# A change to a kernel

A Trainium2 kernel in raw Bass. Each change is traced through the code before it is run; then its result is given, and at the end why.

## The inputs

From the reference program:

~~~python
kernel_name = 'mk_gnn_preln_d4_gnn_r32_a3d53d'
~~~

The reference program's inputs, by name, type and shape:

~~~text
x: float32 [3125, 16]
src: int32 [103125]
dst: int32 [103125]
edge_attr_4: float32 [103125, 4]
edge_attr_8: float32 [103125, 8]
L0_gnn_fe_W1: float32 [32, 9]
L0_gnn_fe_b1: float32 [9]
L0_gnn_fe_W2: float32 [9, 9]
L0_gnn_fe_b2: float32 [9]
L0_gnn_fe_W3: float32 [9, 9]
L0_gnn_fe_b3: float32 [9]
L0_gnn_fx_W1: float32 [25, 9]
L0_gnn_fx_b1: float32 [9]
L0_gnn_fx_W2: float32 [9, 9]
L0_gnn_fx_b2: float32 [9]
L0_gnn_fx_W3: float32 [9, 16]
L0_gnn_fx_b3: float32 [16]
L1_gnn_enet_w: float32 [256, 4]
L1_gnn_enet_b: float32 [256]
L1_gnn_root: float32 [16, 16]
L1_gnn_bias: float32 [16]
L1_gnn_gamma: float32 [16]
L1_gnn_beta: float32 [16]
L2_gnn_kernel: float32 [8, 256]
L2_gnn_bias: float32 [256]
L3_gnn_W_tp: float32 [16, 16, 16]
L3_gnn_weight: float32 [16, 16]
L3_gnn_bias: float32 [16]
~~~

## The kernel

This version passes the check below. Parts that the changes do not touch are left out, as marked.

~~~python
import concourse.bass as bass
from concourse import mybir
from contextlib import ExitStack
def gnn_program(
    nc: bass.Bass,
    x_in, src_in, dst_in, ea4_in, ea8_in,
    fe_W1, fe_b1, fe_W2, fe_b2, fe_W3, fe_b3,
    fx_W1, fx_b1, fx_W2, fx_b2, fx_W3, fx_b3,
    enet_w, enet_b, root, c_bias, gamma, beta,
    k2_w, k2_b, w_tp, w_out, b_out,
    out,
):
# ... lines 13 to 16 left out
    N, F = x_in.shape
    E = src_in.shape[0]
    HID = fe_W2.shape[0]
    ROWS, BLOCKS = 114, 28
# ... lines 21 to 25 left out
    T = 816
    NG = T // GT
    EC = GT * 128
    FULL = E // EC
    REST_P = (E - FULL * EC) // GT
    REST_T = (E - FULL * EC) % GT
    WIN = 128
# ... lines 33 to 41 left out
    K1, K2 = ea4_in.shape[1] + 1, ea8_in.shape[1] + 1
    ROUNDS = 3
    DENSE_PER_ROUND = 6
    assert N <= WIDTH < PAD_NODE - WIN and E <= 128 * T and REST_T and NG % 2 == 0
# ... lines 46 to 55 left out
    with ctx:
# ... lines 57 to 69 left out
        ea8 = sb("ea8", [128, T, K2 - 1])
# ... lines 71 to 86 left out
        first_f = sb("first_f", [1, NG])
        first_i = sb("first_i", [1, NG], i32)
        first_b = sb("first_b", [128, NG])
# ... lines 90 to 96 left out
        ident = sb("ident", [128, 128])
# ... lines 98 to 112 left out
        bd_y2 = sb("bd_y2", [128, GT, K2 * F])
# ... lines 114 to 121 left out
        S = sb("S", [ROWS, BLOCKS, F])
# ... lines 123 to 149 left out
        tT = [sb(f"tT{b}", [128, 128]) for b in range(2)]
        zr = [sb(f"zr{b}", [128, GT, HID]) for b in range(2)]
        yw = sb("yw", [128, GT, K2, F])
        iota_i = yw[:, :, :, :].rearrange("p t k o -> p (t k o)")[:, 0:SPAN4].bitcast(i32)
        msg = [sb(f"msg{b}", [128, GT, F]) for b in range(2)]
        parts = [sb(f"parts{b}", [128, GT, 2 * F + 1], fp16) for b in range(2)]
        spread = [sb(f"spread{b}", [128, GT, 128], fp16) for b in range(2)]
        spread7 = [oh[1][b][:, :, :].rearrange("p c e -> p (c e)")[:, 0:GT * 2 * Q7 * F]
                   .rearrange("p (t s q f) -> p t s q f", t=GT, s=2, f=F) for b in range(2)]
        win = [sb(f"win{b}", [128, 2 * F], fp16) for b in range(2)]
        P9 = 2 * F - 2 * HID
        ohm = [sb(f"ohm{b}", [128, GT, SPAN4], fp16) for b in range(2)]
# ... lines 162 to 167 stand in the diff
        s_w = sem("weights_loaded")
        s_iota = sem("iota_made")
        s_const = sem("constants_made")
        s_tab0 = sem("tables_cleared")
        s_lohi = sem("lo_hi_made")
        s_loht = sem("lo_hi_transposed")
        s_stage = sem("lo_hi_staged")
# ... lines 175 to 199 left out
        s_red = sem("gather_banks_read")
        s_in = sem("edge_input_made")
        s_tr = sem("edge_input_transposed")
        s_tc = sem("transposed_copied")
        s_z = sem("z_made")
        s_y = sem("y_banks_full")
        s_yr = sem("y_banks_read")
# ... lines 207 to 236 left out
        def skewed(eng, stages):
            top = max(lag for lag, _ in stages)
            for s in range(PRO):
                for lag, stage_of in stages:
                    if s - lag >= 0:
                        stage_of(s - lag, (s - lag) % 2)
            with eng.Fori(0, (NG - PRO) // 2) as i:
                for h in range(2):
                    for lag, stage_of in stages:
                        stage_of(i * 2 + (PRO + h - lag), (h - lag) % 2)
            for s in range(NG, NG + top):
                for lag, stage_of in stages:
                    if s - lag < NG:
                        stage_of(s - lag, (s - lag) % 2)
        def wait_reuse(eng, sm, base, g, per, back=2):
            if isinstance(g, int) and g < back:
                if isinstance(base, int) and base > 0:
                    eng.wait_ge(sm, base * per)
            else:
                eng.wait_ge(sm, (base + g - back + 1) * per)
# ... lines 257 to 264 left out
        L1_BASE, L2_BASE, L3_BASE = ROUNDS * NG, (ROUNDS + 1) * NG, (ROUNDS + 2) * NG
        Y2_BASE = 2 * NG
        s_w_all = [0]
        @block.sync
        def _(eng):
            eng.wait_ge(s_idx0, 2)
            def load_edges(t, src, sm):
                at, rest = FULL * EC, FULL * EC + REST_P * GT
                k = "k" if len(src.shape) == 2 else ""
                eng.dma_start(t[:, 0:FULL * GT].rearrange("p (g t) -> p g t", t=GT) if not k else
                              t[:, 0:FULL * GT, :].rearrange("p (g t) k -> p g (t k)", t=GT),
                              src[0:at].rearrange("(g p t) -> p g t", p=128, t=GT) if not k else
                              src[0:at, :].rearrange("(g p t) k -> p g (t k)", p=128, t=GT)).then_inc(sm, 16)
                if k:
                    eng.dma_start(t[0:REST_P, FULL * GT:FULL * GT + GT, :],
                                  src[at:rest, :].rearrange("(p t) k -> p t k", t=GT)).then_inc(sm, 16)
                    eng.dma_start(t[REST_P:REST_P + 1, FULL * GT:FULL * GT + REST_T, :],
                                  src[rest:E, :].rearrange("(p t) k -> p t k", p=1)).then_inc(sm, 16)
                else:
                    eng.dma_start(t[0:REST_P, FULL * GT:FULL * GT + GT],
                                  src[at:rest].rearrange("(p t) -> p t", t=GT)).then_inc(sm, 16)
                    eng.dma_start(t[REST_P:REST_P + 1, FULL * GT:FULL * GT + REST_T],
                                  src[rest:E].rearrange("(p t) -> p t", p=1)).then_inc(sm, 16)
            for t, src in zip(idx_i, (dst_in, src_in)):
                load_edges(t, src, s_idx)
            eng.wait_ge(s_w0, 1)
            def load(dst, src):
                eng.dma_start(dst, src).then_inc(s_w, 16)
# ... lines 293 to 298 left out
            for j in range(7):
                at = slice(16 * j, 16 * j + F)
                hid = slice(16 * j, 16 * j + HID)
                load(bd_ab[at, j, 0:HID], fe_W1[0:F, :])
                load(bd_ab[at, j, HID:2 * HID], fe_W1[F:2 * F, :])
                load(bd_m[hid, j, :], fe_W3)
                load(bd_x1[at, j, :], fx_W1[0:F, :])
# ... lines 306 to 308 left out
                load(bd_root[at, j, :], root)
                load(bd_out[at, j, :], w_out)
            for t in range(GT):
                load(bd_e[HID * t:HID * (t + 1), t, :], fe_W2)
                load(bd_e[GT * HID:GT * HID + 1, t, :], fe_b2.rearrange("(z n) -> z n", z=1))
                at = slice(16 * t, 16 * t + F)
                load(bd_y1[at, t, 0:(K1 - 1) * F], enet_w)
                load(bd_y1[at, t, (K1 - 1) * F:K1 * F], enet_b)
                load(bd_y2[at, t, 0:(K2 - 1) * F], k2_w)
                load(bd_y2[at, t, (K2 - 1) * F:K2 * F], k2_b)
            load(wt[:, :, :], w_tp.rearrange("(h p) w -> p h w", p=128))
            for t, src in ((ea4, ea4_in), (ea8, ea8_in)):
                load_edges(t, src, s_w)
# ... lines 322 to 333 left out
            def wide(base, slot, side, skip=0):
                n, w = GT - skip, (GT - skip) * 128
                def load_group(g, b):
                    wait_reuse(eng, s_oh[slot], base, g, 1)
                    lo = lo_dram[side][bass.ds(g * GT + skip, n), :].rearrange("(z a) p -> z (a p)", z=1)
                    hi = hi_dram[side][bass.ds(g * GT + skip, n), :].rearrange("(z a) p -> z (a p)", z=1)
                    eng.dma_start(bc[slot][b][0:ROWS, 0:w], lo.broadcast_to([ROWS, w])).then_inc(s_bc[slot][b], 16)
                    eng.dma_start(bc[slot][b][ROWS:128, 0:w],
                                  hi.broadcast_to([128 - ROWS, w])).then_inc(s_bc[slot][b], 16)
                return load_group
            def windowed(base):
                def load_group(g, b):
                    wait_reuse(eng, s_oh[0], base, g, 1)
                    at = rel_dram[bass.ds(g * GT, GT), :].rearrange("(z a) p -> z (a p)", z=1)
                    eng.dma_start(bc[0][b][:, :], at.broadcast_to([128, EC])).then_inc(s_bc[0][b], 16)
# ... lines 349 to 377 left out
        def _(eng):
# ... lines 379 to 383 left out
            eng.memset(ident[:, :], 0.0).then_inc(s_g, 1)
            eng.wait_ge(s_g, 1)
            eng.affine_select(out=ident[:, :], in_=ident[:, :], compare_op=ALU.not_equal, fill=1.0, base=0,
# ... lines 387 to 404 left out
            def spreads(base, sbase, mask, nq, two_f):
                def spread_group(g, b):
                    eng.wait_ge(s_lo, base + g + 1)
                    wait_reuse(eng, s_sc, base, g, 1)
                    p0 = 2 * F - two_f
                    out_ap = spread[b][:, :, 0:nq * two_f].rearrange("p t (q c) -> p t q c", c=two_f)
                    eng.tensor_tensor(
                        out_ap,
                        parts[b][:, :, p0:2 * F].unsqueeze(2).broadcast_to([128, GT, nq, two_f]),
                        mask[:, bass.ds(g * GT, GT), :].unsqueeze(3).broadcast_to([128, GT, nq, two_f]),
                        ALU.mult).then_inc(s_sp, 1)
                skewed(eng, [(0, spread_group)])
            eng.wait_ge(s_mx, 1)
            eng.partition_all_reduce(aall[:, :], amax[:, :], 128, bass.bass_isa.ReduceOp.absmax).then_inc(s_ma, 1)
            def spreads7(base):
# ... lines 420 to 429 left out
                skewed(eng, [(0, spread_group)])
            def fetches(base, tab, dst, used):
# ... lines 432 to 441 left out
                skewed(eng, [(0, fetch_group)])
            def main(windows):
                if windows:
                    eng.wait_ge(s_srci, 1)
                    with eng.Fori(0, ROUNDS) as r:
                        eng.wait_ge(s_tw, r * 16 + 16)
                        fetches(r * NG, tabB_dram, g1, s_xr)
                    eng.wait_ge(s_tw, (ROUNDS + 1) * 16)
                    fetches(L1_BASE, tabH_dram, gx, s_tr)
                else:
                    with eng.Fori(0, ROUNDS) as r:
                        spreads(r * NG, r * NG, q7d, Q7, 2 * HID)
                    spreads(L1_BASE, L1_BASE, q4d, Q4, 2 * F)
                if windows:
                    spreads7(L2_BASE)
                    spreads7(L3_BASE)
                else:
                    spreads(L2_BASE, L2_BASE, q4s, Q4, 2 * F)
# ... lines 460 to 466 left out
        def _(eng):
            eng.wait_ge(s_const, 2)
            eng.wait_ge(s_first, 1)
            eng.matmul(bank[4][:, 0:NG], ones[0:1, :], first_f[:, :], start=True, stop=True).then_inc(s_fb, 1)
            def turn_array(a, src):
# ... lines 472 to 474 left out
                for c in range(7):
                    w = min(128, T - 128 * c)
                    dst = bank[2 * (a % 2) + c // 4][0:w, (c % 4) * 128:(c % 4 + 1) * 128]
                    mm = eng.transpose(dst, src[:, 128 * c:128 * c + w], ident[:, :])
# ... lines 479 to 482 left out
            eng.matmul(bank[5][0:1, 0:1], bad[:, 1:2], ones[:, 0:1], start=True, stop=True).then_inc(s_fb, 1)
            turn_array(1, lo_f)
            turn_array(2, hi_f)
            def count_group(g, b):
                eng.wait_ge(s_coh, g + 1)
                for t in range(GT):
                    mm = eng.matmul(acc[1][:, 0:BLOCKS], ohm[b][:, t, 0:128], ohm[b][:, t, 128:128 + BLOCKS],
                                    start=isinstance(g, int) and g == 0 and t == 0,
                                    stop=isinstance(g, int) and g == NG - 1 and t == GT - 1)
                mm.then_inc(s_cmm, 1)
            count = [(1, count_group)]
            def dense(n, dense_in, w, spare=0):
                eng.wait_ge(s_di, n + (1 + spare))
                for k in range(4):
                    mm = eng.transpose(bank[0][0:112, k * ROWS:(k + 1) * ROWS],
                                       dense_in[:, 7 * k:7 * k + 7, :].rearrange("p j f -> p (j f)"),
                                       ident[0:ROWS, 0:ROWS])
# ... lines 500 to 502 left out
                for k in range(4):
                    mm = eng.matmul(bank[1][0:ROWS, k * o:(k + 1) * o], dT[0:112, k * ROWS:(k + 1) * ROWS],
                                    w[:, :, :].rearrange("p j o -> p (j o)"), start=True, stop=True)
                mm.then_inc(s_dm, 1)
            def sums(n, nq, two_f, blocks):
                eng.wait_ge(s_ae, n + 1)
                for jj in range(blocks):
                    mm = eng.transpose(bank[2 + jj // 4][0:ROWS, (jj % 4) * nq * two_f:(jj % 4 + 1) * nq * two_f],
                                       accs[0:nq * two_f, jj * ROWS:(jj + 1) * ROWS],
                                       ident[0:nq * two_f, 0:nq * two_f])
                mm.then_inc(s_at, 1)
            def gathers(base, tabs, per_bank, slots, sbase, banks=(0, 1, 2, 3)):
                f = tabs[0].shape[3]
                inc = 4 // len(banks)
                views = [t[:, :, :, :].rearrange("p k (h c) f -> p k c h f", c=2) for t in tabs]
                def gather_group(g, b):
                    for n, k in enumerate(banks):
                        at = n // 2 if len(tabs) == 2 else 0
                        slot = slots[at]
                        if n % 2 == 0:
                            eng.wait_ge(s_oh[slot], sbase + g + 1)
                        if isinstance(g, int) and g == 0:
                            if k == 0 and isinstance(base, int):
                                eng.wait_ge(s_red, base * 4)
                        else:
                            eng.wait_ge(s_red, (base + g) * 4 + (inc * (n + 1) - 4))
                        for t in range(per_bank):
                            tile = (n * per_bank + t) % GT
                            for c in range(2):
                                for p in range(2):
                                    mm = eng.matmul(bank[k][:, t * HI * f:(t + 1) * HI * f],
                                                    oh[slot][b][:, c, tile * 128:(tile + 1) * 128],
                                                    views[at][:, p, c, :, :],
# ... lines 536 to 538 left out
            def rest_gathers(base, tab, per_bank, banks_of):
                f = tab.shape[3]
                view = tab[:, :, :, :].rearrange("p k (h c) f -> p k c h f", c=2)
                def gather_group(g, b):
                    eng.wait_ge(s_oh[1], base + g + 1)
                    wait_reuse(eng, s_red, base, g, 4)
                    for n, k in enumerate(banks_of(b)):
                        for t in range(per_bank):
                            at = n * per_bank + t
                            for c in range(2):
                                for p in range(2):
                                    mm = eng.matmul(bank[k][:, t * HI * f:(t + 1) * HI * f],
                                                    oh[1][b][:, c, at * 128:(at + 1) * 128], view[:, p, c, :, :],
# ... lines 552 to 563 stand in the diff
            def window_gathers(xbase, f):
                def gather_group(g, b):
                    eng.wait_ge(s_wc, xbase + g + 1)
                    eng.wait_ge(s_oh[0], xbase + g + 1)
                    for t in range(GT):
                        for p in range(2):
                            mm = eng.matmul(bank[b][:, t * f:(t + 1) * f], oh[0][b][:, 0, t * 128:(t + 1) * 128],
                                            win[b][:, p * f:(p + 1) * f], start=p == 0, stop=p == 1)
                    mm.then_inc(s_xg, 1)
                return gather_group
# ... lines 574 to 583 left out
            def window_table(k, tab, f):
                for c in range(4):
                    for jj in range(7):
                        src = by_block(tab)[0:ROWS, 7 * c + jj, :, :].rearrange("p k f -> p (k f)")
                        mm = eng.transpose(bank[c][0:2 * f, jj * 57:(jj + 1) * 57].bitcast(fp16), src,
                                           ident16b[0:ROWS, 0:ROWS])
                    mm.then_inc(s_tt, 1)
            def window_sums(done, m):
                eng.wait_ge(s_ac, done)
                per = 512 // m
                for j in range(BLOCKS):
                    mm = eng.matmul(bank[2 + j // per][0:ROWS, (j % per) * m:(j % per + 1) * m],
                                    sums_w[0:m, j * ROWS:(j + 1) * ROWS], ident[0:m, 0:m], start=True, stop=True)
                mm.then_inc(s_at, 1)
            def scatters(base, sbase, m, span):
                def scatter_group(g, b):
                    eng.wait_ge(s_om, base + g + 1)
                    eng.wait_ge(s_sp, sbase + g + 1)
                    first = isinstance(g, int) and g == 0
                    last = isinstance(g, int) and g == NG - 1
                    for t in range(GT):
                        for a in range(-(-span // SPAN7)):
                            lo, hi = a * SPAN7, min(span, (a + 1) * SPAN7)
                            mm = eng.matmul(acc[a][0:m, 0:hi - lo], spread[b][:, t, 0:m], ohm[b][:, t, lo:hi],
# ... lines 608 to 610 left out
            def scatters7(base, sbase):
                def scatter_group(g, b):
                    eng.wait_ge(s_om, base + g + 1)
                    eng.wait_ge(s_sp, sbase + g + 1)
                    first = isinstance(g, int) and g == 0
                    last = isinstance(g, int) and g == NG - 1
                    for t in range(GT):
                        for p in range(2):
                            mm = eng.matmul(acc[p][0:Q7 * F, 0:SPAN7],
                                            spread7[b][:, t, p, :, :].rearrange("p q f -> p (q f)"),
                                            ohm[b][:, t, 0:SPAN7],
                                            start=first and t == 0, stop=last and t == GT - 1)
                    mm.then_inc(s_sc, 1)
                return scatter_group
            def sums7(n):
                eng.wait_ge(s_ae, n + 1)
                for p in range(2):
                    for j in range(BLOCKS // Q7):
                        mm = eng.transpose(bank[2 + p][0:ROWS, j * Q7 * F:(j + 1) * Q7 * F],
# ... lines 630 to 642 stand in the diff
            def y_read(ybase, n):
                def free(g):
                    if ybase or not (isinstance(g, int) and g == 0):
                        eng.wait_ge(s_yr, g * n + ybase)
                return free
            def z_of(base):
                def z_group(g, b):
                    eng.wait_ge(s_tc, base + g + 1)
                    wait_reuse(eng, s_hi, base, g, 1)
                    k = GT * HID
                    eng.matmul(ybank[b][:, 0:k], tT[b][0:k + 1, :],
# ... lines 654 to 668 stand in the diff
            nd = ROUNDS * DENSE_PER_ROUND
            turn16 = lambda b: gx[b][:, :, :].rearrange("p t f -> p (t f)")
            def main(windows):
                if not windows:
                    turn_array(3, lo_f)
                    turn_array(4, hi_f)
                    skewed(eng, count)
                eng.wait_ge(s_w, s_w_all[0])
                with eng.Fori(0, ROUNDS) as r:
                    d = r * DENSE_PER_ROUND
                    base = r * NG
                    dense(d, Hn, bd_ab)
                    eng.wait_ge(s_rx, r * 2 + 1)
                    eng.transpose(bank[2][0:1, 0:128], amax[:, 0:1], ident[:, :]).then_inc(s_rt, 1)
                    eng.wait_ge(s_rx, r * 2 + 2)
                    eng.matmul(bank[2][:, 128:129], ones[0:1, :], top1[:, :], start=True,
                               stop=True).then_inc(s_rt, 1)
                    eng.wait_ge(s_tab, r + 1)
                    middle = (turns(base, GT * HID + 1, lambda b: h1[b][:, :], s_in, 1, z_read(base)), z_of(base))
                    if windows:
                        window_table(r, tabA, HID)
                        skewed(eng, [(0, window_turns(r + 1, s_xr, base, 1, 2 * HID)),
                                     (0, rest_gathers(base, tabB, 4, lambda b: (2 + b,))),
                                     (0, window_gathers(base, HID)), (1, middle[0]),
                                     (3, window_scatters(base, P9, 2 * HID + 1)), (1, middle[1])])
                        window_sums((r + 1) * NG, 2 * HID + 1)
                    else:
                        skewed(eng, [(0, gathers(base, (tabA, tabB), 4, (0, 1), base)), (1, middle[0]),
                                     (3, scatters(base, base, Q7 * 2 * HID, SPAN7)), (1, middle[1])])
# ... lines 698 to 703 left out
                eng.wait_ge(s_tab, ROUNDS + 1)
                skewed(eng, [(0, rest_gathers(L1_BASE, tabH, 2, lambda b: (2 * b, 2 * b + 1)) if windows else
                              gathers(L1_BASE, (tabH,), 2, (0,), L1_BASE)),
                             (1, turns(L1_BASE, 128, turn16, s_red, 4, y_read(0, 2), windows)),
                             (3, window_scatters(L1_BASE, 0, 2 * F) if windows else
                              scatters(L1_BASE, L1_BASE, Q4 * 2 * F, SPAN4)),
                             (1, y_of(L1_BASE, 0, bd_y1, K1, 4))])
                if windows:
                    window_sums(L1_BASE + NG, 2 * F)
                else:
                    sums(ROUNDS, Q4, 2 * F, BLOCKS // Q4)
                dense(nd, Hn, bd_root, 1)
                for k in range(2):
                    eng.wait_ge(s_bn, k + 1)
# ... lines 718 to 731 stand in the diff
                eng.wait_ge(s_tab, ROUNDS + 3)
                if windows:
                    window_table(ROUNDS + 1, tabH, F)
                    skewed(eng, [(0, window_turns(ROUNDS + 2, s_red, L3_BASE, 4, 2 * F)),
                                 (1, window_gathers(L2_BASE, F)),
                                 (3, scatters7(L3_BASE, NG))])
                    sums7(1)
                else:
                    skewed(eng, [(0, gathers(L3_BASE, (tabH,), 2, (0,), L3_BASE)),
                                 (3, scatters(L3_BASE, L3_BASE, Q4 * 2 * F, SPAN4))])
                    sums(ROUNDS + 2, Q4, 2 * F, BLOCKS // Q4)
# ... lines 743 to 749 left out
            for k in range(HI + 1):
                if k < HI:
                    if k >= 2:
                        eng.wait_ge(s_oc, k - 1)
                    for c in range(4):
                        mm = eng.transpose(bank[k % 2][:, c * ROWS:(c + 1) * ROWS],
                                           of[:, 2 * k + c // 2, (c % 2) * 128:(c % 2 + 1) * 128],
                                           ident[0:ROWS, 0:ROWS])
                    mm.then_inc(s_ot, 1)
                if k >= 1:
                    eng.wait_ge(s_oc, k)
                    for c in range(2):
                        j = 2 * (k - 1) + c
                        for half in range(2):
                            at = (2 * c + half) * ROWS
                            mm = eng.matmul(bank[4][0:ROWS, j * F:(j + 1) * F], (dT, accs)[(k - 1) % 2][:, at:at + ROWS],
# ... lines 766 to 769 left out
        def _(eng):
            def stage_array(a):
                for h in range(2):
# ... lines 773 to 776 left out
                    copied = eng.activation(stage[0:rows, a % 2, 512 * h:512 * h + w],
                                            bank[2 * (a % 2) + h][0:rows, 0:w], ACT.Copy)
                    if h:
                        copied = eng.activation(stage[0:T - 768, a % 2, 768:896],
                                                bank[2 * (a % 2) + h][0:T - 768, 256:384], ACT.Copy)
# ... lines 782 to 784 left out
            def dense(n):
                eng.wait_ge(s_dt, n + 1)
                eng.activation(dT[0:112, 0:4 * ROWS], bank[0][0:112, 0:4 * ROWS], ACT.Copy).then_inc(s_dc, 1)
            def sums(n, done, m, span):
                eng.wait_ge(s_sc, done)
                if span == SPAN7:
                    eng.activation(accs[0:m, 0:span], acc[0][0:m, 0:span], ACT.Copy).then_inc(s_ae, 1)
                else:
                    eng.activation(accs[0:m, 0:SPAN7], acc[0][0:m, 0:SPAN7], ACT.Copy)
                    eng.activation(accs[0:m, SPAN7:span], acc[1][0:m, 0:span - SPAN7], ACT.Copy).then_inc(s_ae, 1)
            def sums7(done):
                eng.wait_ge(s_sc, done)
                eng.activation(accs[0:Q7 * F, 0:SPAN7], acc[0][0:Q7 * F, 0:SPAN7], ACT.Copy)
                eng.activation(accs[0:Q7 * F, SPAN7:2 * SPAN7], acc[1][0:Q7 * F, 0:SPAN7],
                               ACT.Copy).then_inc(s_ae, 1)
# ... lines 800 to 810 stand in the diff
                    eng.wait_ge(s_z, base + g + 1)
                    used(g)
                    z = ybank[b][:, 0:GT * HID].rearrange("p (t f) -> p t f", f=HID)
# ... lines 814 to 820 stand in the diff
                        at = g * n + c
                        eng.wait_ge(s_y, at + (ybase + 1))
                        if not (isinstance(g, int) and g == 0):
# ... lines 824 to 830 stand in the diff
            def hi_parts(src, ready, rbase, per, scale, used):
                def hi_group(g, b):
                    eng.wait_ge(ready, (rbase + g + 1) * per)
                    used(g)
                    eng.activation(parts[b][:, :, 0:F], src[b][:, :, :], ACT.Copy, scale=scale).then_inc(s_hi, 1)
                return hi_group
            def window_copies(xbase, two_f):
                def copy_group(g, b):
                    eng.wait_ge(s_wt, xbase + g + 1)
                    wait_reuse(eng, s_xg, xbase, g, 1)
                    eng.activation(win[b][:, 0:two_f], bank[b][:, 0:two_f], ACT.Copy).then_inc(s_wc, 1)
                return copy_group
            def gathered_copies(xbase, base, reader):
                def copy_group(g, b):
                    eng.wait_ge(s_xg, xbase + g + 1)
                    wait_reuse(eng, reader, base, g, 1)
                    eng.activation(gx[b][:, :, :], bank[b][:, 0:GT * F].rearrange("p (t f) -> p t f", f=F),
                                   ACT.Copy).then_inc(s_red, 4)
                return copy_group
            def window_table(k, two_f):
                for c in range(4):
                    eng.wait_ge(s_tt, 4 * k + (c + 1))
                    eng.activation(tab_w[0:two_f, 7 * c * ROWS:7 * (c + 1) * ROWS],
                                   bank[c][0:two_f, 0:7 * ROWS // 2].bitcast(fp16), ACT.Copy).then_inc(s_td, 1)
            def store_table(k, tab, src):
                eng.wait_ge(s_tf, k + 1)
                view = tab.rearrange("(j r) f -> r j f", r=ROWS)
                eng.dma_start(view, src).then_inc(s_tw, 16)
            def used_by(sm, base):
                return lambda g: wait_reuse(eng, sm, base, g, 1)
            nd = ROUNDS * DENSE_PER_ROUND
            def main(windows):
# ... lines 863 to 866 left out
                with eng.Fori(0, ROUNDS) as r:
                    base = r * NG
                    dense(r * DENSE_PER_ROUND)
                    turn = turned(base, GT * HID + 1, s_z, base, 1)
                    if windows:
                        store_table(r, tabB_dram, AB[:, :, HID:2 * HID])
                        window_table(r, 2 * HID)
                        skewed(eng, [(0, window_copies(base, 2 * HID)), (1, turn),
                                     (1, z_parts(base, used_by(s_sc, base)))])
                    else:
                        skewed(eng, [(0, turn), (0, z_parts(base, used_by(s_sp, base)))])
                        sums(r, (r + 1) * NG, Q7 * 2 * HID, SPAN7)
# ... lines 879 to 881 left out
                if windows:
                    store_table(ROUNDS, tabH_dram, V[:, :, :])
                skewed(eng, [(0, turned(L1_BASE, 128, s_y, 0, 2)), (0, y_bias(0, K1, 4)),
                             (0, hi_parts(msg, s_msg, 0, 1, sc[:, 4:5],
                                          used_by(s_sc if windows else s_sp, L1_BASE)))])
                if not windows:
                    sums(ROUNDS, L1_BASE + NG, 128, SPAN4)
                dense(nd)
# ... lines 890 to 901 stand in the diff
                    sums7(L2_BASE + NG)
                else:
                    sums(ROUNDS + 1, L2_BASE + NG, 128, SPAN4)
                root_of(4, st2[:, :])
                hi = hi_parts(gx, s_red, L3_BASE, 4, 1.0, used_by(s_sp, sbase + NG))
                if windows:
                    window_table(ROUNDS + 1, 2 * F)
                    skewed(eng, [(0, window_copies(L2_BASE, 2 * F)), (1, gathered_copies(L2_BASE, L3_BASE, s_lo)),
                                 (1, hi)])
                else:
                    skewed(eng, [(0, hi)])
                if windows:
                    sums7(L3_BASE + NG)
                else:
                    sums(ROUNDS + 2, L3_BASE + NG, 128, SPAN4)
# ... lines 917 to 921 left out
            for k in range(HI):
# ... lines 923 to 925 left out
                eng.activation((dT, accs)[k % 2][:, 0:4 * ROWS], bank[k % 2][:, 0:4 * ROWS], ACT.Copy).then_inc(s_oc, 1)
            dense(nd + 1)
        @block.vector
        def _(eng):
# ... lines 930 to 939 left out
            for t in (bd_ab, bd_m, bd_x1, bd_m1, bd_2, bd_3, bd_root, bd_out, bd_e, bd_y1, bd_y2, X, U, V, S):
                eng.memset(t[:, :, :], 0.0)
            for t in (ea4, ea8):
# ... lines 943 to 972 left out
            link(eng.tensor_copy(first_b[:, :], bank[4][:, 0:NG]))
            grouped = lambda v: v.rearrange("p (g t) -> p g t", t=GT)
            eng.tensor_tensor(grouped(rel[:, :]), grouped(idx_f[0]),
                              first_b[:, :].unsqueeze(2).broadcast_to([128, NG, GT]),
# ... lines 977 to 983 left out
            link(eng.tensor_scalar(bad1[:, :], bank[5][0:1, 0:1], 0.5, None, ALU.is_lt))
# ... lines 985 to 995 left out
            def destinations():
# ... lines 997 to 1005 left out
                skewed(eng, [(0, count_group)])
                eng.wait_ge(s_cmm, NG)
# ... lines 1008 to 1012 left out
            for c, t in ((0, bd_e), (1, bd_y1), (2, bd_y2), (3, ea4), (4, ea8)):
# ... lines 1014 to 1018 left out
            def power(at, src, top, more=1.0):
                s, inv = sc[:, at:at + 1], sc[:, at + 1:at + 2]
                link(eng.tensor_scalar(inv, src, 2.0 ** -60, None, ALU.max))
# ... lines 1022 to 1025 left out
            for at, w, e, k in ((4, 1, 3, K1), (6, 2, 4, K2)):
# ... lines 1027 to 1029 left out
                power(at, wmax[:, e:e + 1], PART_TOP, 1.0 / H_SCALE)
# ... lines 1031 to 1043 left out
            def table(tab, src, scale, to_turn=False):
                hi, lo = [by_block(tab)[0:ROWS, :, k, :] if to_turn else tab[0:ROWS, k, :, :] for k in range(2)]
                link(eng.tensor_scalar(hi, src, scale, None, ALU.mult))
                return eng.scalar_tensor_tensor(lo, src, scale, hi, ALU.mult, ALU.subtract)
            def onehots(base, slot, reader, rbase, per, w=EC):
                def onehot_group(g, b):
                    eng.wait_ge(s_bc[slot][b], (base + g + (2 - b)) * 16)
                    wait_reuse(eng, reader, rbase, g, per)
# ... lines 1052 to 1063 left out
            def select(k, dst, per, f):
                view = bank[k][:, 0:per * HI * f].rearrange("p (t h f) -> p t f h", h=HI, f=f)
                return eng.tensor_reduce(dst, view, AX.X, ALU.max)
            def select9(base, windows):
                def select_group(g, b):
                    if windows:
                        eng.wait_ge(s_gat, (base + g + 1) * 4)
                        select(2 + b, g1[b][:, ND:GT, :], NP, HID).then_inc(s_red, 4)
                        eng.wait_ge(s_red, (base + g + 1) * 4)
                        eng.wait_ge(s_gd[b], (base + g + (2 - b)) * (8 * ND))
                        eng.wait_ge(s_xg, base + g + 1)
                        eng.tensor_tensor(gs[:, :, :], bank[b][:, 0:GT * HID].rearrange("p (t f) -> p t f", f=HID),
                                          g1[b][:, :, :], ALU.add).then_inc(s_xr, 1)
                        eng.wait_ge(s_xr, base + g + 1)
                    else:
                        for k in range(4):
                            eng.wait_ge(s_gat, (base + g) * 4 + (k + 1))
                            select(k, (g0, g1[0])[k // 2][:, (k % 2) * 4:(k % 2) * 4 + 4, :], 4, HID).then_inc(s_red, 1)
                        eng.wait_ge(s_red, (base + g) * 4 + 4)
                        eng.tensor_tensor(gs[:, :, :], g0[:, :, :], g1[0][:, :, :], ALU.add).then_inc(s_gs, 1)
                        eng.wait_ge(s_gs, base + g + 1)
                    wait_reuse(eng, s_tr, base, g, 1)
                    eng.tensor_scalar(h1[b][:, 0:GT * HID], gs[:, :, :].rearrange("p t f -> p (t f)"), 0.0,
                                      sc[:, 1:2], ALU.max, ALU.mult).then_inc(s_in, 1)
                return select_group
            def select16(base, reader, windows=False):
                def select_group(g, b):
                    wait_reuse(eng, reader, base, g, 1)
                    for k in range(2 if windows else 4):
                        n = 2 if windows else 1
                        eng.wait_ge(s_gat, (base + g) * 4 + n * (k + 1))
# ... lines 1095 to 1107 stand in the diff
                    eng.wait_ge(s_yr, g * n + (n + ybase))
                    eng.tensor_reduce(msg[b][:, :, :], yw[:, :, 0:k, :].rearrange("p t k o -> p t o k"), AX.X,
                                      ALU.add).then_inc(s_msg, 1)
                return message_group
            def low9(base):
                def low_group(g, b):
                    eng.wait_ge(s_hi, base + g + 1)
                    eng.tensor_tensor(parts[b][:, :, P9 + HID:2 * F], zr[b][:, :, :], parts[b][:, :, P9:P9 + HID],
                                      ALU.subtract).then_inc(s_lo, 1)
                return low_group
            def low16(base, src, scale):
                def low_group(g, b):
                    eng.wait_ge(s_hi, base + g + 1)
                    eng.scalar_tensor_tensor(parts[b][:, :, F:2 * F], src[b][:, :, :], scale,
# ... lines 1122 to 1131 left out
            def window_sum(base, m):
                def sum_group(g, b):
                    start = start_of(eng, g)
                    if not (isinstance(g, int) and g == 0):
                        eng.wait_ge(s_ac, base + g)
                    eng.wait_ge(s_sc, base + g + 1)
                    to = sums_w[0:m, bass.ds(start, WIN)]
                    eng.tensor_tensor(to, acc[b][0:m, 0:WIN], to, ALU.add).then_inc(s_ac, 1)
                return sum_group
            def window_sums(m, f, p0, inv):
                per = 512 // m
                for k in range(0, BLOCKS, per):
                    n = min(per, BLOCKS - k)
                    d = bank[2 + k // per][0:ROWS, 0:n * m].rearrange("p (j f) -> p j f", f=m)
# ... lines 1146 to 1152 left out
            def sums(nq, f, inv):
                blocks = BLOCKS // nq
                to = S[:, :, :].rearrange("p (q j) f -> p j q f", j=blocks)
                tmp = W[:, :, :].rearrange("p (q j) f -> p j q f", j=blocks)
                for k in range(0, blocks, 4):
                    n = min(4, blocks - k)
                    d = bank[2 + k // 4][0:ROWS, 0:n * nq * 2 * f].rearrange("p (j q s f) -> p j q s f", q=nq,
# ... lines 1160 to 1163 left out
                    for j in range(n):
                        ins = eng.scalar_tensor_tensor(to[:, k + j, :, 0:f], d[:, j, :, 1, :], inv,
                                                       tmp[:, k + j, :, 0:f], ALU.mult, ALU.add)
                return ins
            def sums7(inv):
                to = S[:, :, :].rearrange("p (q j) f -> p j q f", j=BLOCKS // Q7)
                tmp = W[:, :, :].rearrange("p (j q) f -> p j q f", q=Q7)
                hi, lo = [bank[2 + p][0:ROWS, 0:BLOCKS * F].rearrange("p (j q f) -> p j q f", q=Q7, f=F)
                          for p in range(2)]
                link(eng.tensor_scalar(tmp, hi, inv, None, ALU.mult))
                for j in range(BLOCKS // Q7):
                    ins = eng.scalar_tensor_tensor(to[:, j, :, :], lo[:, j, :, :], inv, tmp[:, j, :, :],
                                                   ALU.mult, ALU.add)
                return ins
            def made(f):
                return bank[1][0:ROWS, 0:BLOCKS * f].rearrange("p (j f) -> p j f", f=f)
            prologue = chained[0]
            def main(windows):
# ... lines 1182 to 1193 left out
                with eng.Fori(0, ROUNDS) as r:
# ... lines 1195 to 1203 left out
                    eng.tensor_reduce(top1[:, :], bank[2][0:1, 0:128], AX.X, ALU.max).then_inc(s_rx, 1)
                    eng.wait_ge(s_rt, r * 2 + 2)
                    power(0, bank[2][:, 128:129], TABLE_TOP)
# ... lines 1207 to 1215 left out
                    base = r * NG
                    src_side = onehots(base, 1, s_gat, base, 4, NP * 128 if windows else EC)
                    if windows:
                        link(eng.memset(sums_w, 0.0))
                        skewed(eng, [(0, window_onehots(base)), (0, src_side), (1, select9(base, True)),
# ... lines 1221 to 1225 left out
                    else:
                        skewed(eng, [(0, onehots(base, 0, s_gat, base, 4)), (0, src_side),
# ... lines 1228 to 1246 left out
                chained[0] = before + ROUNDS * LINKS
                chain_base[0] = 0
                nd = ROUNDS * DENSE_PER_ROUND
# ... lines 1250 to 1256 left out
                stages = [(0, onehots(L1_BASE, 1 if windows else 0, s_gat, L1_BASE, 4, NP * 128 if windows else EC)),
                          (2, message(L1_BASE, 0, 0, ea4, K1, 4)), (1, select16(L1_BASE, s_tr, windows)),
                          (2, low16(L1_BASE, msg, sc[:, 4:5]))]
                if windows:
                    link(eng.memset(sums_w, 0.0))
                    skewed(eng, stages + [(2, onehot_m(L1_BASE, rel, WIN)), (4, window_sum(L1_BASE, 2 * F))])
                    eng.wait_ge(s_at, ROUNDS + 1)
                    link(window_sums(2 * F, F, 0, sc[0:ROWS, 5:6]))
                else:
                    skewed(eng, stages + [(2, onehot_m(L1_BASE, m4d, SPAN4))])
                    eng.wait_ge(s_at, ROUNDS + 1)
# ... lines 1268 to 1273 left out
                for k in range(2):
# ... lines 1275 to 1279 left out
                    ins = eng.tensor_scalar(cm[:, :], bank[1][0:ROWS, 0:F], 1.0 / N, None, ALU.mult)
# ... lines 1281 to 1286 left out
                eng.wait_ge(s_std, norms[0])
                link(eng.reciprocal(cm[:, :], cm[:, :]))
                link(eng.tensor_tensor(cm[:, :], cm[:, :], bias["g"][:, :], ALU.mult))
                link(eng.tensor_tensor(W[:, :, :], W[:, :, :], bcf(cm), ALU.mult))
                link(eng.tensor_tensor(W[:, :, :], W[:, :, :], bcf(bias["be"]), ALU.add))
                link(eng.scalar_tensor_tensor(W[:, :, :], W[:, :, :], 0.01, W[:, :, :], ALU.mult, ALU.max))
                link(eng.tensor_tensor(X[:, :, :], X[:, :, :], W[:, :, :], ALU.add))
                link(norm())
# ... lines 1295 to 1301 stand in the diff
                                 (2, message(L2_BASE, Y2_BASE, NG, ea8, K2, 2)),
                                 (1, select16(L2_BASE, s_tr)), (2, low16(L2_BASE, msg, sc[:, 6:7])),
                                 (2, onehot_m(L2_BASE, m4s, SPAN4))])
                eng.wait_ge(s_at, ROUNDS + 2)
                link(sums7(sc[0:ROWS, 7:8]) if windows else sums(Q4, F, sc[0:ROWS, 7:8]))
                link(eng.tensor_tensor(X[:, :, :], X[:, :, :], S[:, :, :], ALU.add))
                link(norm())
                table(tabH, Hn[:, :, :], H_SCALE, windows).then_inc(s_tab, 1)
                if windows:
                    skewed(eng, [(0, window_onehots(L2_BASE)), (2, low16(L3_BASE, gx, 1.0)),
                                 (2, onehot_m(L3_BASE, ms, SPAN7))])
                else:
                    skewed(eng, [(0, onehots(L3_BASE, 0, s_gat, L3_BASE, 4)), (1, select16(L3_BASE, s_lo)),
                                 (2, low16(L3_BASE, gx, 1.0)), (2, onehot_m(L3_BASE, m4s, SPAN4))])
                eng.wait_ge(s_at, ROUNDS + 3)
# ... lines 1317 to 1322 left out
                eng.tensor_copy(U[:, :, :], bank[4][0:ROWS, 0:BLOCKS * F].rearrange("p (j f) -> p j f", f=F)) \
# ... lines 1324 to 1332 left out
def kernel(**a):
# ... lines 1334 to 1340 left out
    arrays = [g("x"), g("src"), g("dst"), g("edge_attr_4"), g("edge_attr_8")]
# ... lines 1342 to 1359 left out
~~~

## The check

Each version is built for the chip and then run in the instruction-level simulator with its race detector on. The run must end, and the outputs must be finite and agree with the reference within bounds. A version can fail by a data race, a semaphore race, a deadlock, NaN or inf, wrong values, a read of memory that it has not written, or a refusal by the build. The simulator fills memory that was never written with NaN and refuses most reads of bytes that still belong to an earlier tile. The race detector takes semaphore waits and drains, with what follows from them, as order. Queue order serves between TensorE's matmuls and transposes, except in the row-tile case below; on another engine it does not order a compute instruction's write after an earlier compute instruction's read, whatever the distance. It also counts as data races, when nothing orders them, two engines on one PSUM bank and 32-partition quadrant, reads included; two matmuls from different row tiles of one tiling mode into one bank and quadrant; and two Pool instructions in which different Q7 cores both read or both write the same 16 partitions, the cores being counted from each operand's start partition. A wait on an engine's compute instruction covers its earlier compute instructions. Most reads of SBUF or PSUM bytes last written under another tensor's name are refused, padding included.

## Change 1, to the kernel above

~~~diff
--- before.py
+++ after.py
@@ -162,6 +162,7 @@
         bank = [ctx.enter_context(nc.psum_tensor(f"bank{i}", [128, 512], fp32)) for i in range(8)]
         acc = bank[4:6]
         ybank = bank[6:8]
+        ybank4 = bank[2:4] + bank[6:8]
         s_idx = sem("idx_loaded")
         s_idx0 = sem("idx_padded")
         s_w0 = sem("weights_cleared")
@@ -552,12 +553,14 @@
                                                     start=(c == 0 and p == 0), stop=(c == 1 and p == 1))
                         mm.then_inc(s_gat, 4 * per_bank // NP)
                 return gather_group
-            def window_turns(table_done, free, fbase, per, two_f):
+            def window_turns(table_done, free, fbase, per, two_f, turned=False):
                 def window_group(g, b):
                     start = start_of(eng, g)
                     if isinstance(g, int) and g == 0:
                         eng.wait_ge(s_td, table_done * 4)
                     wait_reuse(eng, free, fbase, g, per)
+                    if turned:
+                        wait_reuse(eng, s_tc, fbase, g, 1)
                     eng.matmul(bank[b][:, 0:two_f], tab_w[0:two_f, bass.ds(start, WIN)],
                                ident16b[0:two_f, 0:two_f], start=True, stop=True).then_inc(s_wt, 1)
                 return window_group
@@ -630,13 +633,13 @@
                                            accs[0:Q7 * F, p * SPAN7 + j * ROWS:p * SPAN7 + (j + 1) * ROWS],
                                            ident[0:Q7 * F, 0:Q7 * F])
                 mm.then_inc(s_at, 1)
-            def turns(base, cols, src, ready, per, bank_free, fetched=False):
+            def turns(base, cols, src, ready, per, bank_free, fetched=False, to=ybank):
                 def turn_group(g, b):
                     eng.wait_ge(ready, (base + g + 1) * per)
                     if fetched:
                         eng.wait_ge(s_gd[b], (base + g + (2 - b)) * (8 * ND))
                     bank_free(g)
-                    eng.transpose(ybank[b][0:cols, 384:512], src(b), ident[:, :]).then_inc(s_tr, 1)
+                    eng.transpose(to[b][0:cols, 384:512], src(b), ident[:, :]).then_inc(s_tr, 1)
                 return turn_group
             def z_read(base):
                 return lambda g: wait_reuse(eng, s_hi, base, g, 1)
@@ -654,15 +657,18 @@
                                bd_e[0:k + 1, :, :].rearrange("p t o -> p (t o)"),
                                start=True, stop=True).then_inc(s_z, 1)
                 return z_group
-            def y_of(base, ybase, w, k, per):
+            def y_of(base, ybase, w, k, per, to=ybank):
                 def y_group(g, b):
                     eng.wait_ge(s_tc, base + g + 1)
                     n = GT // per
                     for c in range(n):
                         at = g * n + c
-                        if c >= 2:
-                            eng.wait_ge(s_yr, at + (ybase - 1))
-                        eng.matmul(ybank[c % 2][:, 0:per * k * F], tT[b][:, :],
+                        if len(to) == 2:
+                            if c >= 2:
+                                eng.wait_ge(s_yr, at + (ybase - 1))
+                        elif ybase or not (isinstance(g, int) and g == 0):
+                            eng.wait_ge(s_yr, at + (ybase - 3))
+                        eng.matmul(to[c % len(to)][:, 0:per * k * F], tT[b][:, :],
                                    w[:, c * per:(c + 1) * per, :].rearrange("p t o -> p (t o)"),
                                    start=True, stop=True).then_inc(s_y, 1)
                 return y_group
@@ -718,14 +724,16 @@
                     eng.matmul(bank[1][0:ROWS, 0:F], ones[0:ROWS, 0:ROWS], cs[:, :], start=True,
                                stop=True).then_inc(s_bm, 1)
                 eng.wait_ge(s_tab, ROUNDS + 2)
-                middle = (turns(L2_BASE, 128, turn16, s_red, 4, y_read(Y2_BASE, 4)),
-                          y_of(L2_BASE, Y2_BASE, bd_y2, K2, 2))
-                if windows:
+                if windows:
+                    middle = (turns(L2_BASE, 128, turn16, s_red, 4, lambda g: None, False, bank[0:2]),
+                              y_of(L2_BASE, Y2_BASE, bd_y2, K2, 2, ybank4))
                     window_table(ROUNDS, tabH, F)
-                    skewed(eng, [(2, middle[0]), (0, window_turns(ROUNDS + 1, s_red, L2_BASE, 4, 2 * F)),
+                    skewed(eng, [(2, middle[0]), (0, window_turns(ROUNDS + 1, s_red, L2_BASE, 4, 2 * F, True)),
                                  (1, window_gathers(L1_BASE, F)), (2, middle[1]), (4, scatters7(L2_BASE, 0))])
                     sums7(0)
                 else:
+                    middle = (turns(L2_BASE, 128, turn16, s_red, 4, y_read(Y2_BASE, 4)),
+                              y_of(L2_BASE, Y2_BASE, bd_y2, K2, 2))
                     skewed(eng, [(0, gathers(L2_BASE, (tabH,), 2, (0,), L2_BASE)), (1, middle[0]),
                                  (3, scatters(L2_BASE, L2_BASE, Q4 * 2 * F, SPAN4)), (1, middle[1])])
                     sums(ROUNDS + 1, Q4, 2 * F, BLOCKS // Q4)
@@ -800,11 +808,11 @@
             def root_of(n, view):
                 eng.wait_ge(s_var, n + 1)
                 eng.activation(view, view, ACT.Sqrt, bias=eps_t[0:ROWS, :], scale=1.0).then_inc(s_std, 1)
-            def turned(base, cols, reader, rbase, per):
+            def turned(base, cols, reader, rbase, per, src=ybank):
                 def copy_group(g, b):
                     eng.wait_ge(s_tr, base + g + 1)
                     wait_reuse(eng, reader, rbase, g, per)
-                    eng.activation(tT[b][0:cols, :], ybank[b][0:cols, 384:512], ACT.Copy).then_inc(s_tc, 1)
+                    eng.activation(tT[b][0:cols, :], src[b][0:cols, 384:512], ACT.Copy).then_inc(s_tc, 1)
                 return copy_group
             def z_parts(base, used):
                 def parts_group(g, b):
@@ -814,7 +822,7 @@
                     eng.activation(zr[b][:, :, :], z, ACT.Relu, scale=sc[:, 2:3])
                     eng.activation(parts[b][:, :, P9:P9 + HID], z, ACT.Relu, scale=sc[:, 2:3]).then_inc(s_hi, 1)
                 return parts_group
-            def y_bias(ybase, k, per):
+            def y_bias(ybase, k, per, banks=ybank):
                 def bias_group(g, b):
                     n = GT // per
                     for c in range(n):
@@ -824,7 +832,7 @@
                             eng.wait_ge(s_msg, g + (ybase // 2))
                         elif ybase:
                             eng.wait_ge(s_msg, ybase // 2)
-                        y = ybank[c % 2][:, 0:per * k * F].rearrange("p (t k o) -> p t k o", k=k, o=F)
+                        y = banks[c % len(banks)][:, 0:per * k * F].rearrange("p (t k o) -> p t k o", k=k, o=F)
                         eng.activation(yw[:, c * per:(c + 1) * per, k - 1, :], y[:, :, k - 1, :],
                                        ACT.Copy).then_inc(s_yb, 1)
                 return bias_group
@@ -890,12 +898,12 @@
                 root_of(2, cm[:, :])
                 root_of(3, st2[:, :])
                 sbase = 0 if windows else L2_BASE
-                turn = turned(L2_BASE, 128, s_y, Y2_BASE // 4, 4)
+                turn = turned(L2_BASE, 128, s_y, Y2_BASE // 4, 4, bank[0:2] if windows else ybank)
                 hi = hi_parts(msg, s_msg, NG, 1, sc[:, 6:7], used_by(s_sp, sbase))
                 if windows:
                     window_table(ROUNDS, 2 * F)
                     skewed(eng, [(0, window_copies(L1_BASE, 2 * F)), (1, gathered_copies(L1_BASE, L2_BASE, s_tr)),
-                                 (2, turn), (2, y_bias(Y2_BASE, K2, 2)), (2, hi)])
+                                 (2, turn), (2, y_bias(Y2_BASE, K2, 2, ybank4)), (2, hi)])
                 else:
                     skewed(eng, [(0, turn), (0, y_bias(Y2_BASE, K2, 2)), (0, hi)])
                 if windows:
@@ -1095,13 +1103,13 @@
                         at = (ND if windows else 0) + 2 * k
                         select((2 * b if windows else 0) + k, gx[b][:, at:at + 2, :], 2, F).then_inc(s_red, n)
                 return select_group
-            def message(base, ybase, mbase, ea, k, per):
+            def message(base, ybase, mbase, ea, k, per, banks=ybank):
                 def message_group(g, b):
                     n = GT // per
                     wait_reuse(eng, s_hi, base, g, 1)
                     for c in range(n):
                         eng.wait_ge(s_yb, g * n + (c + ybase + 1))
-                        y = ybank[c % 2][:, 0:per * k * F].rearrange("p (t k o) -> p t k o", k=k, o=F)
+                        y = banks[c % len(banks)][:, 0:per * k * F].rearrange("p (t k o) -> p t k o", k=k, o=F)
                         e = ea[:, bass.ds(g * GT + c * per, per), :].unsqueeze(3)
                         eng.tensor_tensor(yw[:, c * per:(c + 1) * per, 0:k - 1, :], y[:, :, 0:k - 1, :],
                                           e.broadcast_to([128, per, k - 1, F]), ALU.mult).then_inc(s_yr, 1)
@@ -1295,7 +1303,7 @@
                 table(tabH, Hn[:, :, :], H_SCALE, windows).then_inc(s_tab, 1)
                 if windows:
                     skewed(eng, [(0, window_onehots(L1_BASE)), (4, low16(L2_BASE, msg, sc[:, 6:7])),
-                                 (3, message(L2_BASE, Y2_BASE, NG, ea8, K2, 2)),
+                                 (3, message(L2_BASE, Y2_BASE, NG, ea8, K2, 2, ybank4)),
                                  (3, onehot_m(L2_BASE, ms, SPAN7))])
                 else:
                     skewed(eng, [(0, onehots(L2_BASE, 0, s_gat, L2_BASE, 4)),
~~~

### Trace

1. The diff, hunk by hunk.
 - `ybank4 = bank[2:4] + bank[6:8]` names banks 2, 3, 6, 7.
 - `window_turns` gains `turned`, which adds a `wait_reuse` on s_tc before the matmul into bank[b].
 - `turns` gains `to`, the destination of the transpose, columns 384:512.
 - `y_of` gains `to`; with four banks each y matmul waits on s_yr four matmuls back.
 - PE round L2, windows side: turns go to banks 0 and 1, y goes to `ybank4`, and window_turns gets True. The other side keeps its old arguments.
 - `turned` gains `src`, and `y_bias` gains `banks`, both on the scalar engine.
 - The scalar L2 call passes bank[0:2] and `ybank4`.
 - `message` gains `banks`, and the vector L2 call passes `ybank4`.

2. Operands of the new accesses. The transpose is fp32 128x128 into bank[b] columns 384:512, which end at the 2 KiB bank edge. The y matmul writes `per * k * F` = 2·K2·F columns, the same width as before. The readers of the banks are ScalarE and VectorE, which the Trainium skill's PSUM page lists as able to read PSUM. No new SBUF tensor is made. The shapes close.

3. Do the y banks agree between engines? c = 0, 1, 2, 3 gives banks 2, 3, 6, 7 in `y_of`, `y_bias` and `message`, since all index `c % 4` into the same list. With n = GT // 2, and GT = 8 from the four waits per group (Y2_BASE // 4, 4), each bank serves one c. They agree.

4. Is a y bank rewritten too early? For group g, c, `at = 4g + c`, and the wait is s_yr >= at + Y2_BASE - 3. For g = 1, c = 0 that is Y2_BASE + 1, so message c = 0 of group 0 has read bank 2. That VectorE instruction followed a wait on s_yb, so the bias read of the same bank is also done. For g = 0, c = 0 the wait is Y2_BASE - 3, below the count already reached at the end of L1, where L1 makes 2·NG = Y2_BASE increments. For g = 0, c = 3 it is Y2_BASE, which covers all L1 reads. Banks 2 and 3 were last read by ScalarE in `window_table`, and `window_turns` for group 0 waits s_td for all four banks before any y matmul. Banks 6 and 7 at g = 0 (c = 2, 3) wait for Y2_BASE - 1 and Y2_BASE, past the L1 reads of those banks. Ordered.

5. Is bank[b] shared safely in data terms? Its chain for group g is:
 - window_turns writes, inc s_wt.
 - window_copies reads, inc s_wc.
 - window_gathers writes, inc s_xg.
 - gathered_copies reads, inc s_red by 4.
 - turns waits s_red `(base + g + 1) * per` and writes, inc s_tr.
 - turned reads, inc s_tc.
 - window_turns(g+2) waits s_red and s_tc for g.
 Each change of engine has a wait, so no PSUM bank conflict shows along this chain.

6. Can the new wait be met in the order in which the queues run? TensorE's list is `(2, middle[0])`, `(0, window_turns(...))`, `(1, window_gathers)`, `(2, middle[1])`, `(4, scatters7)`. ScalarE's list is `(0, window_copies)`, `(1, gathered_copies)`, `(2, turn)`, `(2, y_bias)`, `(2, hi)`. `skewed` runs the stages of one step in list order on each engine.
 - Step 0, PE: window_turns(0) has g < 2, so `wait_reuse` waits s_tc >= L2_BASE. L1 and the rounds made (ROUNDS + 1)·NG increments, which is L2_BASE. It passes; s_wt reaches L1_BASE + 1.
 - Step 0, ACT: window_copies(0) passes; s_wc reaches L1_BASE + 1.
 - Step 1, PE: window_turns(1) waits s_tc >= L2_BASE again and passes; s_wt = L1_BASE + 2. window_gathers(0) then gives s_xg = L1_BASE + 1.
 - Step 1, ACT: window_copies(1), then gathered_copies(0), which takes s_red to (L2_BASE + 1)·4.

7. Step 2 on PE. turns(0) waits s_red >= (L2_BASE + 1)·4, which is met, and transposes into bank 0; s_tr = L2_BASE + 1. window_turns(2) comes next. Its s_red wait is (L2_BASE + 2 - 2 + 1)·4, met. Its new wait is s_tc >= L2_BASE + 2 - 2 + 1 = L2_BASE + 1. That needs turned(0).
 Where is turned(0) on ACT? It is in step 2 with lag 2, third work in the list. Before it stand window_copies(2) and gathered_copies(1).
 - window_copies(2) begins with `eng.wait_ge(s_wt, xbase + g + 1)` = L1_BASE + 3. The only increment to L1_BASE + 3 is that of window_turns(2), which stands behind the s_tc wait.
 So PE waits for turned(0) on ACT, and ACT waits for window_turns(2) on PE. Both engines execute their waits in program order.

8. Is there a way out of the cycle? Could s_tc be ahead of L2_BASE? `y_of` waits `base + g + 1` on the same semaphore with base L2_BASE, and that wait guards its read of tT; one increment per `turned` group gives exactly L2_BASE. Could s_wt be ahead? Its L2 windows start at L1_BASE, one per group in the rounds, as `window_copies(L1_BASE, ...)` counts. PRO is left out, but the prologue and the Fori keep the same stage order, so either place meets it. Before the change the s_red wait of window_turns(2) asked only for gathered_copies(0), at ACT step 1, so it did not close a loop.

9. Could VectorE release anything? Its work raises s_yr, s_msg, s_lo and one-hot semaphores, none of them s_tc or s_wt. gathered_copies(1) would need window_gathers(1), which on PE also stands after window_turns(2). The cycle stays.

10. Does the non-windows side matter? It keeps its calls and defaults: `to=ybank` has length 2, so `y_of` takes the old branch. Which side the inputs take is decided in left-out lines by the flag from `bad`; a run wholly on that side would not meet the cycle. The diff is aimed at the windows side.

11. Weighing. The data hazards on banks 0 to 3 and 6, 7 close by the waits in steps 4 and 5. The wait added to window_turns closes a two-engine cycle at group 2 of L2, independent of timing, whenever the windows side runs. No race stands earlier in the changed code. The forecast is a hang.

Verdict before the run: it deadlocks (chance of passing: 4 in 100).

### Result

The version deadlocked.

~~~text
DeadlockException: Deadlock detected!
simulate(): machine quiescent with 6 timeline(s) still parked — deadlock:
  Core 0: PE waits for ACT, ACT waits for PE.
  The program has branches, so an instruction said to be still to come may never run.
  Core 0: PE is stuck at I-12622 (FusedRegOps, just before kernel.py:564): transposed_copied (Sem143) is 408 and must be >= 409. ACT I-7057 (Activation, kernel.py:815) would add 1, but comes 5 instructions after I-7050, where ACT is stuck; 31 more instructions would add to it.
  Core 0: ACT is stuck at I-7050 (EventSemaphore, just before kernel.py:849): window_transposed (Sem126) is 308 and must be >= 309. PE I-2869 (Matmult, kernel.py:564) would add 1, but comes 1 instruction after I-12622, where PE is stuck; 13 more instructions would add to it.
  Core 0: SP is stuck at I-384 (DMACopy, kernel.py:349): ohX_made (Sem119) is 309 and must be >= 310. DVE I-9485 (TensorScalarPtr, kernel.py:1069) would add 1, but DVE is stuck at it; 44 more instructions would add to it.
  Core 0: DVE is stuck at I-9485 (TensorScalarPtr, kernel.py:1069): window_gathered (Sem128) is 307 and must be >= 308. PE I-2887 (Matmult, kernel.py:573) would add 1, but comes 18 instructions after I-12622, where PE is stuck; 14 more instructions would add to it.
  Core 0: PL is stuck at I-1144 (EventSemaphore, just before kernel.py:425): part_lo_made (Sem150) is 408 and must be >= 409. DVE I-9510 (TensorScalarPtr, kernel.py:1129) would add 1, but comes 17 instructions after I-9485, where DVE is stuck; 47 more instructions would add to it.
~~~

## Trying a fix

Step 7 found it: with NG = 102, PE's `transposed_copied` at 408, needing 409, is `window_turns(2)` awaiting `turned(0)`, while ACT's `window_transposed` at 308, needing 309, is `window_copies(2)`. The guard on `bank[b]` is needed; ACT must run `turn` ahead of `window_copies` in each step.

~~~diff
--- before.py
+++ after.py
@@ -903,6 +903,7 @@
                 if windows:
                     window_table(ROUNDS, 2 * F)
-                    skewed(eng, [(0, window_copies(L1_BASE, 2 * F)), (1, gathered_copies(L1_BASE, L2_BASE, s_tr)),
-                                 (2, turn), (2, y_bias(Y2_BASE, K2, 2, ybank4)), (2, hi)])
+                    skewed(eng, [(2, turn), (0, window_copies(L1_BASE, 2 * F)),
+                                 (1, gathered_copies(L1_BASE, L2_BASE, s_tr)),
+                                 (2, y_bias(Y2_BASE, K2, 2, ybank4)), (2, hi)])
                 else:
                     skewed(eng, [(0, turn), (0, y_bias(Y2_BASE, K2, 2)), (0, hi)])
~~~

At step s, `turned(s - 2)` needs only `turns(s - 2)`, which PE issues before `window_turns(s)`, and y matmuls of earlier steps. Its copy then releases `window_turns(s)`, which releases `window_copies(s)`. No count, lag or space changes. `hi` still waits for `message`, whose needs lie in PE and ACT work already issued by then. The remaining risk is a bank conflict or a wait that the hang hid; the printed chains on banks 0 to 3, 6 and 7 close. Chance of passing: 88 in 100.

The patched version passed the check.

The run confirms that this order of ScalarE's list ends the hang; no race or wrong value followed in the simulator (not run on a chip). The patch cures the fault and keeps the whole change. "must run `turn` ahead of `window_copies` in each step" is too strong: `turned(s - 2)` has to precede `window_copies(s)`, which another lag could also give.

## Why change 1 failed

The deciding rule comes from code and message: each engine passes its waits in program order, so two waits that each need a later instruction of the other engine never end. Before the change, `window_turns(2)` of L2 waited only for s_red, which `gathered_copies` had raised a step earlier. A chip would hang too (not run); the Trainium skill's page on debugging hangs lists unsatisfiable waits as a cause.

The trace in hindsight. Step 7 decided it, and steps 8 and 9 closed the ways out; the message agrees that VectorE cannot help, since it is itself stuck at `window_gathered`, 307 of 308. Step 10 left open which side runs, since the branch lines are left out; the stuck instructions show that the windows side was taken. The bank order found in steps 4 and 5 was not tested in full by the failing run, which stopped first; the patched version keeps those banks and waits and met no race in the simulator.

To carry over. When a wait on a later stage's semaphore is added to an early stage of a skewed pipeline, write out one step of both engines' stage lists and check that the awaited stage does not stand behind a wait that needs, directly or through another engine, the waiting instruction or one after it on its engine.
